# A change to a kernel

A Trainium2 kernel in raw Bass. Each change is traced through the code before it is run; then its result is given, and at the end why.

## The inputs

From the reference program:

~~~python
kernel_name = 'mk_adj_resnorm_d2_adj_r2_a782b7'
_drawn_inputs = setup_inputs
def setup_inputs(seed: int=0):
    np.random.seed(seed)
    _w = jnp.asarray
    def _rec_inputs():
        import jax
        import jax.numpy as jnp
        _gk = jax.random.key(seed)
        x = -0.0002928 + 1 * jax.random.normal(jax.random.fold_in(_gk, 1), (2048, 512), jnp.float32)
        _a = jax.random.bernoulli(jax.random.fold_in(_gk, 2), 0.00390625, (2048, 2048))
        _af = _a.astype(jnp.float32)
        adj = _af
        return (x, adj)
    x, adj = _rec_inputs()
    def _L0_gnn_setup():
        import jax, jax.numpy as jnp
        import numpy as np
        N = 2048
        D_IN = 512
        H = 16
        DH = D_IN // H
        ALPHA = 0.2
        MASK_VAL = -65500.0
        key = jax.random.key(seed)
        ks = jax.random.split(key, 7)
        x = jax.random.normal(ks[0], (N, D_IN), dtype=jnp.float32)
        adj = jax.random.randint(ks[1], (N, N), 0, 2).astype(jnp.float32)
        s = 1.0 / np.sqrt(D_IN)
        W_seq = jax.random.normal(ks[2], (D_IN, D_IN), dtype=jnp.float32) * s
        a1 = jax.random.normal(ks[3], (DH,), dtype=jnp.float32) / np.sqrt(DH)
        a2 = jax.random.normal(ks[4], (DH,), dtype=jnp.float32) / np.sqrt(DH)
        W_out = jax.random.normal(ks[5], (D_IN, D_IN), dtype=jnp.float32) * s
        b_out = jax.random.normal(ks[6], (D_IN,), dtype=jnp.float32) * 0.01
        return {'x': x, 'adj': adj, 'W_seq': W_seq, 'a1': a1, 'a2': a2, 'W_out': W_out, 'b_out': b_out}
    _L0_gnn_all = _L0_gnn_setup()
    _L0_gnn_in = {k: v for k, v in _L0_gnn_all.items() if k in ('W_seq', 'a1', 'a2', 'W_out', 'b_out')}
    del _L0_gnn_all
    def _L1_gnn_setup():
        import jax, jax.numpy as jnp
        import numpy as np
        N = 4096
        D = 512
        def adjacent_mat(adj):
            adj = adj + jnp.eye(adj.shape[0], dtype=adj.dtype)
            deg = jnp.sum(adj, axis=1)
            dinv = jnp.where(deg > 0, deg ** (-0.5), 0.0).astype(adj.dtype)
            return dinv[:, None] * adj * dinv[None, :]
        key = jax.random.key(seed)
        k1, k2 = jax.random.split(key)
        x = jax.random.normal(k1, (N, D), dtype=jnp.float32)
        Coefficient2 = 1e-08 * jnp.ones((N, N), dtype=jnp.float32)
        A = jax.random.uniform(k2, (N, N), dtype=jnp.float32)
        return {'x': x, 'Coefficient2': Coefficient2, 'A': A}
    _L1_gnn_all = _L1_gnn_setup()
    _L1_gnn_in = {k: v for k, v in _L1_gnn_all.items() if k in ()}
    del _L1_gnn_all
    return {'x': x, 'adj': adj, 'L0_gnn_W_seq': _L0_gnn_in['W_seq'], 'L0_gnn_a1': _L0_gnn_in['a1'], 'L0_gnn_a2': _L0_gnn_in['a2'], 'L0_gnn_W_out': _L0_gnn_in['W_out'], 'L0_gnn_b_out': _L0_gnn_in['b_out']}
def setup_inputs(seed=0):
    import zlib
    import numpy as np
    out = dict(_drawn_inputs(seed))
    spreads = {}
    factors = {}
    for name, (base, spread) in spreads.items():
        noise = np.random.default_rng([zlib.crc32(name.encode()), seed]).standard_normal(out[name].shape)
        drawn = base * np.exp(spread * noise) if base else spread * noise
        out[name] = jnp.asarray(drawn.astype(out[name].dtype))
    for name, factor in factors.items():
        out[name] = (out[name] * factor).astype(out[name].dtype)
    return out
~~~

## The kernel

This version passes the check below. Parts that the changes do not touch are left out, as marked.

~~~python
import concourse.bass as bass
from concourse import mybir
from contextlib import ExitStack
N, D, H = 2048, 512, 16
P = 128
NB = N // P
KB = D // P
DH = D // H
C = DH + 1
CH = 512
IPB = 4
NG = NB // IPB
VC = 2 * C
GC = 2 * VC
IW = GC
WIDE = IPB - 1
NACTS = (11, 12)
COMP = 3
FRONT_PIECES = 6
PIECES = 2 * NB + 2
PER_HEAD = 2
NACT0 = 2
NACT1 = 14
LOW = 2.0 ** 11
VLOW = 2.0 ** 7
VSCALE = 64.0
EPS = 1e-5
ALPHA = 0.2
# ... lines 29 to 36 left out
ALU = mybir.AluOpType
ACT = mybir.ActivationFunctionType
AX = mybir.AxisListType
# ... lines 40 to 42 left out
S_SCALE = 2.0 ** -5
STEEP = 2.0 ** 40
QCUTS = [0, 4, 8]
VCUTS = [8, 12, 16]
Q = len(QCUTS) - 1
EARLY = KB - 1
FIRST = 7
WARM = 7
SEQ_BANK = [0, 1, 3, 4, 5, 6, 2] + [b % 2 for b in range(FIRST, NB - 1)] + [2]
SUM_BANK, S_BANK, AB_BANK = 2, 3, 7
RQ = 4
LATE_STAGE = 12
XCUTS = [0, 1, 2, 4, 8, 12, NB]
def build(nc, x, x_turned, adj, adj_turned, w_seq, a1, a2, w_out, b_out, out):
    ctx = ExitStack()
    with ctx:
        def sb(name, shape, dt):
            return ctx.enter_context(nc.sbuf_tensor(name, shape, dt))
        def sem(name):
            return ctx.enter_context(nc.semaphore(name))
        K = 1024
        NST = 4
        adjT = sb("adjT", [P, NB, N], u8)
        S8 = sb("S8", [P, NB, N], u8)
        big = sb("big", [P, 64 * K], u8)
        seq = sb("seq", [P, NB, H, C], fp32)
        rows = sb("rows", [P, 2, N], fp32)
# ... lines 70 to 97 left out
        def stage(b):
            if NST <= b < 2 * NST:
                home, t = ((adjT, 8), (adjT, 12), (S8, 4), (S8, 8))[b - NST]
                return home[:, t:t + 4, :].rearrange("p t n -> p (t n)").bitcast(fp32)
            if b == LATE_STAGE:
                return rows[:, 1, :]
            return big[:, 8 * K * (b % NST):8 * K * (b % NST + 1)].bitcast(fp32)
        def free_at(b):
            if b < 2 * NST or b == LATE_STAGE:
                return 0
            return b - (2 * NST if b < 3 * NST else NST) + 1
        VN = NB * GC
# ... lines 110 to 115 left out
        fill = spare[:, 0:N // 2].bitcast(u8).rearrange("p (c n) -> p c n", c=NG)
        sums16 = spare[:, N // 2:N // 2 + CH]
        wab = spare[:, N:N + 256].bitcast(fp32).rearrange("p (k n) -> p k n", k=KB)
        a12 = spare[:, N + 256:N + 384].bitcast(fp32).rearrange("p (s n) -> p s n", s=2)
        xT = seq[:, :, :, :].rearrange("p b h c -> p b (h c)")[:, :, 0:D].rearrange("p b (k i) -> p b k i", k=KB)
        W = [others[:, 0, :].bitcast(fp32), others[:, 1, :].bitcast(fp32),
             Nm[:, :, :].rearrange("p b c -> p (b c)")[:, 0:D], S8[:, NB - 1, :].bitcast(fp32)]
        wtmp = big[:, 32 * K:48 * K].bitcast(fp32).rearrange("p (s k n) -> p s k n", s=2, k=KB)
        abrow = big[:, 48 * K:50 * K].bitcast(fp32)
        masks = big[:, :].rearrange("p (s b n) -> p s b n", s=2, b=NB)
        z16 = big[:, 0:32 * K].bitcast(fp16).rearrange("p (b s n) -> p b s n", b=NB, s=2)
        r16 = big[:, 32 * K:64 * K].bitcast(fp16).rearrange("p (b s n) -> p b s n", b=NB, s=2)
        WO = big[:, 32 * K:40 * K].bitcast(fp32).rearrange("p (k n) -> p k n", k=KB)
        bias = big[:, 40 * K:42 * K].bitcast(fp32)
        rf = rows[:, :, :].rearrange("p s n -> p (s n)")
        t1 = rf[:, 0:2048].rearrange("p (s n) -> p s n", s=4)
        t2 = rf[:, 2048:3072].rearrange("p (s n) -> p s n", s=2)
# ... lines 133 to 139 left out
        psum = ctx.enter_context(nc.psum_tensor("pb", [P, 8, CH], fp32))
        pb = [psum[:, k, :] for k in range(8)]
        def sums(k, at):
            return bass.AP(psum, (NG * k) * CH + at, [[8 * CH, P], [CH, NG], [IW, IPB], [1, C]])
        def wide_low(k):
            return bass.AP(psum, (NG * k) * CH + VC + C, [[8 * CH, P], [CH, NG], [IW, WIDE], [1, C]])
        def by_bank(t):
            return t.rearrange("p (g i) c -> p g i c", g=NG)
        a_dram = nc.dram_tensor("a_rows", (4, 2 * H, CH), fp32, kind="Internal").ap()
        w_in = [sem(f"w_in{k}") for k in range(KB)]
        a12_in = sem("a12_in")
        bias_in = sem("bias_in")
        x_in = [sem(f"x_in{k}") for k in range(len(XCUTS) - 1)]
        adj_in = [sem(f"adj_in{b}") for b in range(NB)]
        consts = sem("consts")
# ... lines 155 to 160 left out
        seq_ok = sem("seq_ok")
        ab_mm = sem("ab_mm")
        ab_ok = sem("ab_ok")
        near_ok = sem("near_ok")
# ... lines 165 to 174 left out
        abrow_mm = sem("abrow_mm")
        abrow_ok = sem("abrow_ok")
        arow_out = sem("arow_out")
# ... lines 178 to 181 left out
        top_mm = sem("top_mm")
        bmax_ok = sem("bmax_ok")
        e_in = sem("e_in")
        e_ok = sem("e_ok")
        scal_ok = sem("scal_ok")
        first_rows_in = sem("first_rows_in")
        rows_in = [sem(f"rows_in{k}") for k in range(2)]
        act_masked = sem("act_masked")
        dve_cmp = sem("dve_cmp")
        masked = sem("masked")
        first_masked = sem("first_masked")
        built = sem("built")
        weighted_ok = sem("weighted_ok")
# ... lines 195 to 248 left out
        out_v = out.rearrange("(b p) n -> b p n", p=P)
        def load_x(engine, q):
            b0, b1 = XCUTS[q], XCUTS[q + 1]
            engine.dma_start(xT[:, b0:b1, :, :].rearrange("p b k i -> p b (k i)"), x_turned[:, b0:b1, :])\
                  .then_inc(x_in[q], 16)
        def times_a(engine, s, done):
            for k in range(KB):
                engine.tensor_tensor(wtmp[:, s, k, :].rearrange("p (h d) -> p h d", d=DH),
                                     W[k].rearrange("p (h d) -> p h d", d=DH),
                                     a12[:, s, :].unsqueeze(1).broadcast_to((P, H, DH)), ALU.mult).then_inc(done, 1)
        def bank_of(n):
            return (2 * n + 4) % 8
        @block.sync
        def _(sp):
            for k in range(KB):
                sp.dma_start(W[k], w_seq[k * P:(k + 1) * P, :]).then_inc(w_in[k], 16)
            sp.dma_start(a12[:, 0, :], a1.rearrange("(o d) -> o d", o=1).broadcast_to((P, DH))).then_inc(a12_in, 16)
            sp.dma_start(a12[:, 1, :], a2.rearrange("(o d) -> o d", o=1).broadcast_to((P, DH))).then_inc(a12_in, 16)
            def load_near(b):
                if free_at(b):
                    sp.wait_ge(near_ok, free_at(b))
                sp.dma_start(stage(b), near_v[b]).then_inc(adj_in[b], 16)
            load_near(0)
            load_near(1)
            load_x(sp, 4)
            load_near(2)
            load_x(sp, 5)
            for b in range(3, NB):
                load_near(b)
            def load_rows(h, q):
                at = slice(q * CH, (q + 1) * CH)
                sp.dma_start(rows[:, h % 2, at], a_dram[q, h:h + 1, :].broadcast_to((P, CH))).then_inc(rows_in[h % 2], 16)
            sp.wait_ge(near_ok, LATE_STAGE + 1)
            sp.wait_ge(arow_out, 16)
            for q in range(RQ):
                load_rows(1, q)
            for h in range(H - 2):
                if h == 0:
                    sp.wait_ge(first_masked, NG)
                else:
                    sp.wait_ge(masked, NB * h)
                for q in range(RQ):
                    if q:
                        sp.wait_ge(rows_in[h % 2], 16 * (RQ * (h // 2 + h % 2) + q))
                    load_rows(h + 2, q)
            sp.wait_ge(group_done, NG * H)
            for k in range(KB):
                if k:
                    sp.wait_ge(wo_in, 16 * k)
                sp.dma_start(WO[:, k, :], w_out[k * P:(k + 1) * P, :]).then_inc(wo_in, 16)
            sp.wait_ge(wo_in, 16 * KB)
            sp.dma_start(bias, b_out.rearrange("(o d) -> o d", o=1).broadcast_to((P, D))).then_inc(bias_in, 16)
            sp.wait_ge(group_done, NG * (H + 1))
            for b in range(NB):
                if b >= 2:
                    sp.wait_ge(elu_ok, b - 1)
                sp.dma_start(xres[:, b % 2, :], x_v[b]).then_inc(xres_in[b % 2], 16)
            for b in range(NB - 1):
                sp.wait_ge(o_ok, b + 1)
                sp.dma_start(out_v[b], o_sb[:, b % 2, :]).then_inc(out_done[b % 2], 16)
            for c in range(2):
                at = slice(c * (D // 2), (c + 1) * (D // 2))
                sp.wait_ge(o_ok, NB + c)
                sp.dma_start(out_v[NB - 1][:, at], o_sb[:, (NB - 1) % 2, at]).then_inc(out_done[(NB - 1) % 2], 16)
            sp.wait_ge(out_done[0], 16 * (NB // 2))
            sp.wait_ge(out_done[1], 16 * (NB // 2 + 1))
        @block.gpsimd
        def _(pool):
            pool.memset(ident[:, :], 0.0).then_inc(consts, 1)
            pool.memset(chalf[:, :], -0.5).then_inc(consts, 1)
            pool.memset(ones16[:, :], 1.0).then_inc(consts, 1)
            pool.memset(ones8[:, :], 56.0).then_inc(consts, 1)
            pool.memset(adj8[:, :], ADJ8).then_inc(consts, 1)
            pool.wait_ge(consts, 5)
            pool.affine_select(out=ident[:, :], in_=ident[:, :], compare_op=ALU.not_equal, fill=1.0,
                               base=0, pattern=[[-1, P]], channel_multiplier=1).then_inc(consts, 1)
            for k in range(KB):
                pool.wait_ge(w_in[k], 16)
            pool.wait_ge(a12_in, 32)
            times_a(pool, 0, wmul1)
            pool.wait_ge(abrow_ok, 1)
            pool.dma_start(a_dram.rearrange("c s n -> (c s) n"), abrow).then_inc(arow_out, 16)
            pool.wait_ge(arow_out, 16)
            pool.dma_start(rows[:, 0, :].rearrange("p (c n) -> p c n", c=4),
                           a_dram[:, 0:1, :].rearrange("c o n -> o c n").broadcast_to((P, 4, CH))).then_inc(first_rows_in, 16)
            def first_values(before, j0, j1):
                n, nb = before, j1 - j0
                w, t, dst = Wt[:, j0:j1, 0, :], Wt[:, j0:j1, 1, :], vals[:, 0, j0:j1, :]
                for kind in (0, 1):
                    c0 = kind * C
                    pool.wait_ge(built, n)
                    pool.tensor_tensor(w, seq[:, j0:j1, 0, :], vv[:, kind, j0:j1, 0:1].broadcast_to((P, nb, C)),
                                       ALU.mult).then_inc(built, 1)
                    pool.wait_ge(built, n + 1)
                    pool.tensor_scalar(dst[:, :, c0:c0 + C], w, 1.0 / VLOW, None, ALU.mult).then_inc(built, 1)
                    pool.wait_ge(built, n + 2)
                    pool.tensor_scalar(t, dst[:, :, c0:c0 + C], VLOW, None, ALU.mult).then_inc(built, 1)
                    pool.wait_ge(built, n + 3)
                    pool.tensor_tensor(dst[:, :, VC + c0:VC + c0 + C], w, t, ALU.subtract).then_inc(built, 1)
                    n += 4
            pool.wait_ge(scal_ok, 2)
            for q in range(Q):
                j0, j1 = QCUTS[q], QCUTS[q + 1]
                pool.wait_ge(seq_ok, j1)
                pool.memset(seq[:, j0:j1, :, DH:C], 1.0).then_inc(ones_in, 1)
                pool.wait_ge(ones_in, q + 1)
                first_values(8 * q, j0, j1)
            pool.wait_ge(built, 8 * Q)
            pool.sem_inc(first_vals, 1)
            def piece(n):
                last = n - 2 * (NB - 1)
                b, c = min(n // 2, NB - 1), n % 2
                side = near_v if last in (0, 1) else adj_v
                at = slice(c * (N // 2), (c + 1) * (N // 2))
                if last < 0:
                    pool.wait_ge(s_half, b + 1)
                else:
                    pool.wait_ge(s_zero, 1)
                if n:
                    pool.wait_ge(s_both, 16 * n)
                pool.dma_start(S8[:, b, at], side[b][:, at], accum_op=ALU.add).then_inc(s_both, 16)
            def weighted(h):
                pool.wait_ge(vals_ok, h + 1)
                pool.tensor_tensor(Wt[:, :, :, :], seq[:, :, h:h + 1, :].broadcast_to((P, NB, 2, C)),
                                   vv[:, :, :, h:h + 1].rearrange("p k b o -> p b k o").broadcast_to((P, NB, 2, C)),
                                   ALU.mult).then_inc(ahead_ok, 1)
            for n in range(FRONT_PIECES):
                piece(n)
            pool.wait_ge(seq_mm, NB)
            pool.memset(S8[:, NB - 1, :].bitcast(fp32), 0.0).then_inc(s_zero, 1)
            for h in range(2, H):
                weighted(h)
                for n in range(PER_HEAD):
# ... lines 382 to 387 left out
            def less_one(b):
                pool.wait_ge(xres_in[b % 2], 16 * (b // 2 + 1))
                pool.tensor_scalar(xres[:, b % 2, :], xres[:, b % 2, :], -1.0, 1.0, ALU.add, ALU.mult)\
                    .then_inc(less1, 1)
# ... lines 392 to 409 left out
        def _(act):
            def near(b):
                act.wait_ge(adj_in[b], 16)
                act.activation(adjT[:, b, :].bitcast(fp8), stage(b), ACT.Copy, scale=ADJ1,
                               accum_out=rsum[:, b:b + 1], saturate=False).then_inc(near_ok, 1)
            def seq_out(b):
                act.wait_ge(seq_mm, b + 1)
                act.activation(seq[:, b, :, 0:DH], pb[SEQ_BANK[b]][:, :].rearrange("p (h d) -> p h d", h=H),
                               ACT.Copy).then_inc(seq_ok, 1)
            def compare(slot, t, h):
                act.activation(masks[:, slot, t, :].bitcast(i8), rows[:, 1 - slot, :], ACT.Relu,
                               bias=steepb[:, t, bass.ds(h, 1)], scale=STEEP).then_inc(act_masked, 1)
            def late(k, heads):
                act.wait_ge(group_done, (heads + 1) * NG)
                act.wait_ge(joined_ok, heads)
                act.activation(by_bank(Rl[:, :, :]), sums(k, VC), ACT.Copy, scale=1.0 / VLOW).then_inc(low_ok, 1)
            def last_late(k, g):
                act.wait_ge(group_done, H * NG + g + 1)
                act.activation(Rl[:, IPB * g:IPB * (g + 1), :], sums(k, VC)[:, g, :, :], ACT.Copy, scale=1.0 / VLOW)\
                   .then_inc(low_ok, 1)
            for q in range(4):
                load_x(act, q)
            for b in range(5):
                near(b)
            act.wait_ge(abrow_mm, 4)
            act.activation(abrow, pb[AB_BANK][:, :], ACT.Copy).then_inc(abrow_ok, 1)
            for b in range(6):
                seq_out(b)
            near(5)
            seq_out(6)
            act.wait_ge(e_in, 1)
            act.activation(vv[:, 1, :, :], bcol[:, :, :], ACT.Exp).then_inc(e_ok, 1)
            act.activation(vv[:, 0, :, :], bcol[:, :, :], ACT.Exp, scale=ALPHA).then_inc(e_ok, 1)
            act.activation(up[:, :, :], Wt[:, :, 0, 0:H], ACT.Exp, scale=ALPHA - 1.0).then_inc(e_ok, 1)
            seq_out(7)
            near(6)
            near(7)
            seq_out(8)
            act.wait_ge(near_ok, 2 * NST)
            near(8)
            near(9)
            seq_out(9)
            near(10)
            seq_out(10)
            near(11)
# ... lines 455 to 468 left out
            seq_out(14)
            act.wait_ge(first_rows_in, 16)
            act.wait_ge(steep_ok, 1)
            compare(1, 0, 0)
            seq_out(15)
            compare(1, 1, 0)
            act.wait_ge(near_ok, NB)
            def head(h, k, next_rows, nact):
                act.wait_ge(rows_in[(k + 1) % 2], next_rows)
                for t in range(nact):
                    compare(k, t, h + 1)
# ... lines 480 to 489 left out
            def turn(b, count, k0, k1):
                act.wait_ge(h_turned, count)
                if b >= 2:
                    act.wait_ge(o_mm, b - 1)
                act.activation(hT[:, b % 2, k0:k1, :],
                               pb[b % 2][:, k0 * P:k1 * P].rearrange("p (k n) -> p k n", k=k1 - k0),
                               ACT.Copy).then_inc(hT_ok, 1)
            def expo(b):
                act.wait_ge(t_ok, b + 1)
                if b >= 2:
                    act.wait_ge(res_ok, b - 1)
                act.activation(t2[:, b % 2, :], t1[:, b % 4, :], ACT.Exp).then_inc(ex_ok, 1)
            def norm(b):
                s = b % 4
                act.wait_ge(shift_ok, b + 1)
                act.activation(x1[:, b, :], t1[:, s, :], ACT.Identity, bias=shift[:, s:s + 1],
                               scale=rstd[:, s:s + 1]).then_inc(x1_ok, 1)
            def z_high(b):
                act.wait_ge(x1_ok, b + 1)
                act.activation(z16[:, b, 0, :], x1[:, b, :], ACT.Copy, scale=dinv[:, b:b + 1]).then_inc(z_hi_ok, 1)
            def lowpart(n, dst):
                act.wait_ge(lo32_ok, n + 1)
                act.activation(dst, t3[:, n % 2, :], ACT.Copy, scale=LOW).then_inc(part_ok, 1)
# ... lines 513 to 526 left out
            def lowsum(n):
                act.wait_ge(p2_mm_low, n + 1)
                if n >= 2:
                    act.wait_ge(p2_sum, n - 1)
                act.activation(t2[:, n % 2, :], pb[bank_of(n) + 1][:, :], ACT.Copy, scale=1.0 / LOW)\
                   .then_inc(p2_low, 1)
# ... lines 533 to 538 left out
        def _(dve):
# ... lines 540 to 542 left out
            for k in range(KB):
                dve.wait_ge(w_in[k], 16)
            dve.wait_ge(a12_in, 32)
            times_a(dve, 1, wmul)
            for s, product in ((1, wmul), (0, wmul1)):
# ... lines 548 to 553 left out
            dve.tensor_scalar(ident_s[:, :], ident[:, :], S_SCALE, None, ALU.mult, saturate=False).then_inc(consts, 1)
            dve.tensor_copy(pick[:, :, :], ident[:, 0:P:2 * H].unsqueeze(2).broadcast_to((P, 4, P))).then_inc(consts, 1)
            dve.wait_ge(consts, 9)
            def maximum():
                ab_v = pb[AB_BANK][:, :].rearrange("p (m c s h) -> p c m s h", m=4, c=4, s=2)
                dve.wait_ge(ab_mm, 1)
                dve.tensor_copy(up[:, :, :].rearrange("p (c m) h -> p c m h", c=4), ab_v[:, :, :, 0, :]).then_inc(ab_ok, 1)
                dve.tensor_copy(bcol[:, :, :].rearrange("p (c m) h -> p c m h", c=4), ab_v[:, :, :, 1, :]).then_inc(ab_ok, 1)
                dve.wait_ge(ab_ok, 2)
                dve.tensor_reduce(bmaxp[:, :], bcol[:, :, :].rearrange("p b h -> p h b"), axis=AX.X,
                                  op=ALU.max).then_inc(bmax_p, 1)
                dve.tensor_scalar(negb[:, :, :], bcol[:, :, :], -1.0, None, ALU.mult).then_inc(prep, 2)
            def top_of():
                dve.wait_ge(top_turned, 1)
                dve.tensor_reduce(top[:, 0:1], pb[AB_BANK][0:H, 0:P], axis=AX.X, op=ALU.max).then_inc(top_ok, 1)
                dve.wait_ge(top_ok, 1)
                dve.tensor_scalar(top[:, 1:1 + H], ident[0:H, 0:H], top[:, 0:1], None, ALU.mult).then_inc(top_ok, 1)
            def less_max():
                dve.wait_ge(top_mm, 1)
                dve.tensor_copy(bmax[:, :], pb[AB_BANK][:, P:P + H]).then_inc(bmax_ok, 1)
                dve.wait_ge(bmax_ok, 1)
                bm = bmax[:, :].unsqueeze(1).broadcast_to((P, NB, H))
                dve.wait_ge(prep, 2)
                dve.tensor_tensor(bcol[:, :, :], bcol[:, :, :], bm, ALU.subtract).then_inc(prep, 1)
                dve.tensor_tensor(Wt[:, :, 0, 0:H], up[:, :, :], bm, ALU.add).then_inc(prep, 1)
                dve.wait_ge(prep, 4)
                dve.tensor_scalar(Wt[:, :, 0, 0:H], Wt[:, :, 0, 0:H], 0.0, None, ALU.max).then_inc(e_in, 1)
            def own_compare(slot, t, h):
                dve.tensor_scalar(masks[:, slot, t, :], rows[:, 1 - slot, :], negb[:, t, bass.ds(h, 1)],
                                  MASK8, ALU.is_gt, ALU.mult).then_inc(dve_cmp, 1)
            def cut(slot, t0, t1):
                m = masks[:, slot, t0:t1, :].bitcast(u32)
                dve.tensor_tensor(m, m, adjT[:, t0:t1, :].bitcast(u32), ALU.bitwise_and).then_inc(masked, t1 - t0)
            def whole_rows(t0, t1):
                for t in range(t0, t1):
                    own_compare(1, t, 0)
            def half_sums(b0, b1):
                for b in range(b0, b1):
                    dve.wait_ge(near_ok, b + 1)
                    dve.tensor_scalar(S8[:, b, :].bitcast(u16), adjT[:, b, :].bitcast(u16), 3, 0x0101,
                                      ALU.logical_shift_right, ALU.bitwise_and).then_inc(s_half, 1)
            def filled(c):
                at = slice(c * CH, (c + 1) * CH)
                a = adjT[:, :, at].bitcast(u32)
                dve.wait_ge(fill_ok, c + 1)
                dve.tensor_tensor(a, a, fill[:, c, :].bitcast(u32).unsqueeze(1).broadcast_to((P, NB, CH // 4)),
                                  ALU.bitwise_or).then_inc(near_full, 1)
            def first_cut(c):
                at = slice(c * CH, (c + 1) * CH)
                m = masks[:, 1, :, at].bitcast(u32)
                dve.wait_ge(near_full, c + 1)
                dve.tensor_tensor(m, m, adjT[:, :, at].bitcast(u32), ALU.bitwise_and).then_inc(first_masked, 1)
            def last_values(n):
                b0, b1 = VCUTS[n], VCUTS[n + 1]
                dve.wait_ge(seq_ok, b1)
                dve.memset(seq[:, b0:b1, :, DH:C], 1.0).then_inc(last_ones, 1)
                dve.wait_ge(last_ones, n + 1)
                w, hi = Wt[:, b0:b1, :, :], vals[:, 0, b0:b1, 0:VC]
                dve.tensor_tensor(w, seq[:, b0:b1, 0:1, :].broadcast_to((P, b1 - b0, 2, C)),
                                  vv[:, :, b0:b1, 0:1].rearrange("p k b o -> p b k o").broadcast_to((P, b1 - b0, 2, C)),
                                  ALU.mult).then_inc(weighted_ok, 1)
                dve.wait_ge(weighted_ok, n + 1)
                dve.tensor_scalar(hi, w.rearrange("p b k c -> p b (k c)"), 1.0 / VLOW, None, ALU.mult).then_inc(high_ok, 1)
                dve.wait_ge(high_ok, n + 1)
                dve.scalar_tensor_tensor(vals[:, 0, b0:b1, VC:GC], hi, -VLOW, w.rearrange("p b k c -> p b (k c)"),
                                         ALU.mult, ALU.add).then_inc(vals_ok, 1)
            maximum()
            top_of()
            less_max()
            half_sums(0, 4)
            dve.wait_ge(e_ok, 3)
            dve.tensor_scalar(steepb[:, :, :], negb[:, :, :], -STEEP, None, ALU.mult).then_inc(steep_ok, 1)
            for kind, sign in ((0, -1.0), (1, 1.0)):
                dve.tensor_scalar(vv[:, kind, :, :], vv[:, kind, :, :], sign * VSCALE * VLOW, None,
                                  ALU.mult).then_inc(scal_ok, 1)
            dve.wait_ge(first_rows_in, 16)
            whole_rows(NACT0, NB)
            dve.wait_ge(near_ok, 2 * NST)
            half_sums(4, 12)
            last_values(0)
            half_sums(12, NB - 1)
            dve.wait_ge(s_half, NB - 1)
            dve.wait_ge(near_ok, NB)
            filled(0)
            filled(1)
# ... lines 639 to 653 left out
            def acts_of(h):
                return NACTS[h % 2] if h else NACT1
            def acts_to(h):
                return NACT0 + sum(acts_of(g) for g in range(h))
            def cmps_to(h):
                return NB - NACT0 + sum(NB - acts_of(g) for g in range(h))
            def both_cuts(slot, h, s):
                nact, acts, cmps = acts_of(h), acts_to(h), cmps_to(h)
                own_compare(slot, nact + s, h + 1)
                dve.wait_ge(act_masked, acts + s + 1)
                cut(slot, s, s + 1)
                dve.wait_ge(dve_cmp, cmps + s + 1)
                cut(slot, nact + s, nact + s + 1)
            def act_cut(slot, h, t0, t1):
                dve.wait_ge(act_masked, acts_to(h) + t1)
                cut(slot, t0, t1)
            def other_tiles(slot, h, cuts):
                dve.wait_ge(masked, NB * h + cuts)
                dve.wait_ge(others_read, h)
                dve.tensor_tensor(others[:, :, :].bitcast(u32), masks[:, slot, 0:COMP - 1, :].bitcast(u32),
                                  adjT[:, 0:COMP - 1, :].bitcast(u32), ALU.bitwise_xor).then_inc(others_ok, 1)
                dve.tensor_tensor(third.bitcast(u32), masks[:, slot, COMP - 1, :].bitcast(u32),
                                  adjT[:, COMP - 1, :].bitcast(u32), ALU.bitwise_xor).then_inc(others_ok, 1)
            def weighted(h):
                dve.tensor_tensor(Wt[:, :, :, :], seq[:, :, bass.ds(h, 1), :].broadcast_to((P, NB, 2, C)),
                                  vv[:, :, :, bass.ds(h, 1)].rearrange("p k b o -> p b k o").broadcast_to((P, NB, 2, C)),
                                  ALU.mult).then_inc(weighted_ok, 1)
            def high(slot, heads):
                dve.tensor_scalar(vals[:, slot, :, 0:VC], Wt[:, :, :, :].rearrange("p b k c -> p b (k c)"), 1.0 / VLOW,
                                  None, ALU.mult).then_inc(high_ok, 1)
            def rest(slot, heads):
                dve.wait_ge(high_ok, heads + 2)
                dve.scalar_tensor_tensor(vals[:, slot, :, VC:GC], vals[:, slot, :, 0:VC], -VLOW,
                                         Wt[:, :, :, :].rearrange("p b k c -> p b (k c)"),
      ALU.mult, ALU.add).then_inc(vals_ok, 1)
            def joined(k, heads):
                dve.wait_ge(group_done, (heads + 1) * NG)
                dve.wait_ge(low_ok, heads)
                dve.wait_ge(hid_ok, heads)
                dve.tensor_tensor(by_bank(Nm[:, :, :]), sums(k, 0), by_bank(Rl[:, :, :]), ALU.add).then_inc(joined_ok, 1)
            def scaled(h, heads):
                dve.wait_ge(joined_ok, heads + 1)
                dve.tensor_tensor(Nm[:, :, :], Nm[:, :, :], up[:, :, bass.ds(h, 1)].broadcast_to((P, NB, C)),
                                  ALU.mult).then_inc(scaled_ok, 1)
            def lows(k, heads):
                dve.wait_ge(scaled_ok, heads)
                for i in range(WIDE):
                    part = by_bank(Nm[:, :, :])[:, :, i, :]
                    dve.scalar_tensor_tensor(part, wide_low(k)[:, :, i, :], 1.0 / VLOW, part, ALU.mult, ALU.add)\
                       .then_inc(low_read, 1)
            def whole(k, heads):
                dve.wait_ge(low_read, WIDE * heads)
                dve.tensor_tensor(by_bank(Nm[:, :, :]), sums(k, C), by_bank(Nm[:, :, :]), ALU.add).then_inc(banks_read, 1)
            def inverse(heads):
                dve.wait_ge(banks_read, heads + 2)
                dve.reciprocal(recip[:, :], Nm[:, :, DH]).then_inc(recip_ok, 1)
            def divided(h, heads):
                dve.wait_ge(recip_ok, heads)
                dve.tensor_tensor(hid[:, :, bass.ds(h * DH, DH)], Nm[:, :, 0:DH],
                                  recip[:, :].unsqueeze(2).broadcast_to((P, NB, DH)), ALU.mult).then_inc(hid_ok, 1)
            def values(h, slot, made):
                weighted(h)
                dve.wait_ge(weighted_ok, 3)
                high(slot, made)
                rest(slot, made)
            def finish_and_values(h, heads, slot):
                dve.wait_ge(vals_ok, heads + 1)
                joined(slot, heads - 1)
                dve.wait_ge(ahead_ok, h)
                high(slot, heads)
                scaled(h - 1, heads - 1)
                rest(slot, heads)
                lows(slot, heads - 1)
                whole(slot, heads - 1)
                inverse(heads - 1)
                divided(h - 1, heads - 1)
# ... lines 730 to 744 left out
            dve.wait_ge(vals_ok, 2)
            dve.wait_ge(near_ok, NB)
            values(1, 1, 1)
            head(0)
# ... lines 749 to 784 left out
            dve.wait_ge(last_ok, NG)
            dve.reciprocal(recip[:, :], Nm[:, :, DH]).then_inc(last_recip, 1)
            dve.wait_ge(last_recip, 1)
            dve.tensor_tensor(hid[:, :, (H - 1) * DH:H * DH], Nm[:, :, 0:DH],
                              recip[:, :].unsqueeze(2).broadcast_to((P, NB, DH)), ALU.mult).then_inc(hid_ok, 1)
            def lin(b):
                dve.wait_ge(o_mm, b + 1)
                dve.tensor_tensor(t1[:, b % 4, :], pb[2 + b % 2][:, :], bias, ALU.add).then_inc(t_ok, 1)
            def stat(n, src):
                dve.wait_ge(mv_ok, n)
                dve.bn_stats(stats[:, n % 2, :], src).then_inc(st_ok, 1)
                dve.wait_ge(st_ok, n + 1)
                if n >= 4:
                    dve.wait_ge(rstd_ok, n - 3)
                dve.bn_aggr(mv[:, n % 4, :], stats[:, n % 2, :]).then_inc(mv_ok, 1)
            def elu(b):
                t, e = t1[:, b % 4, :], t2[:, b % 2, :]
                dve.wait_ge(ex_ok, b + 1)
                dve.wait_ge(less1, b + 1)
                dve.scalar_tensor_tensor(e, e, 1.0, xres[:, b % 2, :], ALU.min, ALU.add).then_inc(elu_ok, 1)
                dve.wait_ge(elu_ok, b + 1)
                dve.scalar_tensor_tensor(t, t, 0.0, e, ALU.max, ALU.add).then_inc(res_ok, 1)
                dve.wait_ge(res_ok, b + 1)
                stat(b, t)
            def left_over(n, src, scal, high):
                if n >= 2:
                    dve.wait_ge(part_ok, n - 1)
                dve.scalar_tensor_tensor(t3[:, n % 2, :], src, scal, high, ALU.mult, ALU.subtract)\
                   .then_inc(lo32_ok, 1)
            def z_low(b):
                dve.wait_ge(z_hi_ok, b + 1)
                left_over(b, x1[:, b, :], dinv[:, b:b + 1], z16[:, b, 0, :])
# ... lines 817 to 826 left out
            def total(n):
                dve.wait_ge(p2_low, n + 1)
                dve.wait_ge(p2_mm, n + 1)
                dve.tensor_tensor(t1[:, n % 4, :], pb[bank_of(n)][:, :], t2[:, n % 2, :], ALU.add)\
                   .then_inc(p2_sum, 1)
                dve.wait_ge(p2_sum, n + 1)
# ... lines 833 to 837 left out
            def scale_out(b):
                n = NB + b
                dve.wait_ge(rstd_ok, n + 1)
                if b >= 2:
                    dve.wait_ge(out_done[b % 2], 16 * (b // 2))
                dve.tensor_scalar(o_sb[:, b % 2, :], t1[:, n % 4, :], mv[:, n % 4, 0:1],
                                  rstd[:, n % 4:n % 4 + 1], ALU.subtract, ALU.mult).then_inc(o_ok, 1)
# ... lines 845 to 884 left out
        def _(pe):
            i8m = ident8[:, :]
            pe.sem_inc(group_done, NG)
            def project(b, k0, k1):
                bank = pb[SEQ_BANK[b]]
                if k0 == 0 and b in XCUTS and b < FIRST:
                    pe.wait_ge(x_in[XCUTS.index(b)], 16)
                if k0 == 0 and b >= FIRST:
                    pe.wait_ge(seq_ok, 2 if b < FIRST + 2 else b - 1)
                for k in range(k0, k1):
                    if b == 0:
                        pe.wait_ge(w_in[k], 16)
                    last = pe.matmul(bank[:, :], xT[:, b, k, :], W[k], start=(k == 0), stop=(k == KB - 1))
                if k1 == KB:
                    last.then_inc(seq_mm, 1)
            def add_rows(b0, b1):
                pe.wait_ge(near_ok, b1)
                for b in range(b0, b1):
                    for c in range(4):
                        last = pe.matmul(pb[SUM_BANK][2 * H * c:2 * H * (c + 1), :], ones8[:, :].bitcast(fp8),
                                         adjT[:, b, c * CH:(c + 1) * CH].bitcast(fp8), start=(b == 0), stop=(b == NB - 1))
                        if b == NB - 1:
                            last.then_inc(sums_mm, 1)
# ... lines 908 to 916 left out
            for k in range(KB):
                for c in range(4):
                    last = pe.matmul(pb[AB_BANK][2 * H * c:2 * H * (c + 1), :], wab[:, k, :], xT[:, 4 * c:4 * c + 4, k, :],
                                     start=(k == 0), stop=(k == KB - 1))
                    if k == KB - 1:
                        last.then_inc(abrow_mm, 1)
            project(6, 0, 2)
            pe.wait_ge(consts, 9)
            pe.wait_ge(abrow_ok, 1)
            for m in range(4):
                last = pe.matmul(pb[AB_BANK][:, m * P:(m + 1) * P], abrow[:, m * P:(m + 1) * P], ident[:, :],
                                 start=True, stop=True)
            last.then_inc(ab_mm, 1)
            project(6, 2, KB)
            pe.wait_ge(ab_ok, 2)
            pe.wait_ge(bmax_p, 1)
            pe.transpose(pb[AB_BANK][0:H, 0:P], bmaxp[:, :], ident[:, :]).then_inc(top_turned, 1)
            project(7, 0, 2)
            pe.wait_ge(top_ok, 2)
            pe.matmul(pb[AB_BANK][:, P:P + H], ones16[:, :], top[:, 1:1 + H], start=True, stop=True).then_inc(top_mm, 1)
            project(7, 2, KB)
            project(8, 0, KB)
            pe.wait_ge(seq_ok, FIRST)
            add_rows(0, 4)
            project(9, 0, KB)
            project(10, 0, KB)
            project(11, 0, KB)
            add_rows(4, 8)
            project(12, 0, KB)
            project(13, 0, KB)
            add_rows(8, 12)
            add_rows(12, NB - 1)
            project(14, 0, 1)
            add_rows(NB - 1, NB)
            project(14, 1, 3)
            pe.wait_ge(sums_ok, 1)
            pe.wait_ge(seq_ok, FIRST)
            for c in range(4):
                pe.matmul(pb[S_BANK + c][:, :], pick[:, c, :], sums16, start=True, stop=True).then_inc(fill_mm, 1)
            project(14, 3, KB)
            project(15, 0, KB)
            pe.wait_ge(bmax_ok, 1)
            for m in range(4):
# ... lines 960 to 962 left out
            def gate(bank, clear):
                pe.matmul(bank[:, CH - 1:CH], adjT[:, 0, 0:2 * P].bitcast(fp16), adjT[:, 0, 0:2].bitcast(fp16),
                          start=clear, stop=True, skip_group_check=True)
            def one_kind(k, jb, kind):
                return vals[:, k, jb, 0:GC].rearrange("p (s k c) -> p s k c", s=2, k=2)[:, :, kind, :]
            def sums_of(k, ib, kind):
                return bass.AP(psum, (NG * k + ib // IPB) * CH + (ib % IPB) * IW + kind * C, [[8 * CH, P], [VC, 2], [1, C]])
            def slopes(k, g, j0, j1):
                for ib in range(IPB * g, IPB * (g + 1)):
                    for jb in range(j0, j1):
                        pe.matmul(sums_of(k, ib, 0), adjT[:, jb, ib * P:(ib + 1) * P].bitcast(fp8), one_kind(k, jb, 0),
                                  start=False, stop=False, skip_group_check=True)
            def first_slopes():
                j1 = VCUTS[1]
                pe.wait_ge(banks_read, 1)
                pe.wait_ge(first_vals, 1)
                pe.wait_ge(vals_ok, 1)
                pe.wait_ge(seq_ok, NB - 1)
                for g in (0, 1):
                    pe.wait_ge(near_full, g + 1)
                    gate(pb[g], True)
                    slopes(0, g, 0, j1)
                pe.wait_ge(vals_ok, 2)
                pe.wait_ge(seq_ok, NB)
                for g in (0, 1):
                    slopes(0, g, j1, NB)
                for g in (2, 3):
                    pe.wait_ge(near_full, g + 1)
                    gate(pb[g], True)
                    slopes(0, g, 0, NB)
# ... lines 993 to 1045 left out
            def turn_h(b, k0, k1):
                for k in range(k0, k1):
                    last = pe.transpose(pb[b % 2][:, k * P:(k + 1) * P], hid[:, b, k * P:(k + 1) * P], ident[:, :])
                last.then_inc(h_turned, 1)
            def project_out(b, k0, k1):
                for k in range(k0, k1):
                    last = pe.matmul(pb[2 + b % 2][:, :], hT[:, b % 2, k, :], WO[:, k, :],
                                     start=(k == 0), stop=(k == KB - 1))
                if k1 == KB:
                    last.then_inc(o_mm, 1)
            pe.wait_ge(banks_read, 2 + (H - 1))
            pe.wait_ge(hid_ok, 1 + EARLY * P // DH)
            for b in range(2):
                turn_h(b, 0, EARLY)
# ... lines 1060 to 1074 left out
            def term(n, s, jb, left, right):
                b = n % NB
                last = pe.matmul(pb[bank_of(n) + s][:, :], left[:, jb, b * P:(b + 1) * P].bitcast(fp8),
                                 right[:, jb, s, :], start=(jb == 0), stop=(jb == NB - 1))
                if jb == NB - 1:
                    last.then_inc(p2_mm if s == 0 else p2_mm_low, 1)
            def together(n, count, left, right, ready):
                if n >= 3:
                    pe.wait_ge(p2_sum, n - 4 + count)
                for jb in range(NB):
                    pe.wait_ge(part_ok, ready + jb + 1)
                    for m in range(n, n + count):
                        term(m, 1, jb, left, right)
                        term(m, 0, jb, left, right)
            def product(n, left, right):
                if n >= 4:
                    pe.wait_ge(p2_sum, n - 3)
                for s in (1, 0):
                    for jb in range(NB):
                        term(n, s, jb, left, right)
            def last_product(n, left, right):
                b = n % NB
                pe.wait_ge(p2_sum, n - 3)
                for jb in range(NB):
                    term(n, 1, jb, left, right)
                for c in range(2):
                    at = slice(c * (D // 2), (c + 1) * (D // 2))
                    pe.wait_ge(p2_sum, n - 3 + c)
                    for jb in range(NB):
                        last = pe.matmul(pb[bank_of(n + c)][:, at], left[:, jb, b * P:(b + 1) * P].bitcast(fp8), right[:, jb, 0, at],
                                         start=(jb == 0), stop=(jb == NB - 1))
                    last.then_inc(p2_mm, 1)
# ... lines 1107 to 1116 left out
_INS = ["x", "adj", "L0_gnn_W_seq", "L0_gnn_a1", "L0_gnn_a2", "L0_gnn_W_out", "L0_gnn_b_out"]
def kernel(**inputs):
# ... lines 1119 to 1124 left out
    for name in _INS:
        a = _np.ascontiguousarray(inputs[name])
        arrays[f"in_{name}"] = a
        args.append(nc.dram_tensor(f"in_{name}", a.shape, _mybir.dt.from_np(a.dtype), kind="ExternalInput").ap())
    out = nc.dram_tensor("out_0", (N, D), fp32, kind="ExternalOutput").ap()
    turned = _np.ascontiguousarray(arrays["in_x"].reshape(NB, P, KB, P).transpose(3, 0, 2, 1)).reshape(P, NB, D)
    arrays["in_x_turned"] = turned
    args.insert(1, nc.dram_tensor("in_x_turned", turned.shape, fp32, kind="ExternalInput").ap())
    near = _np.ascontiguousarray(_np.asarray(inputs["adj"]).T)
    arrays["in_adj_turned"] = near
    args.insert(3, nc.dram_tensor("in_adj_turned", near.shape, fp32, kind="ExternalInput").ap())
# ... lines 1136 to 1139 left out
~~~

## The check

Each version is built for the chip and then run in the instruction-level simulator with its race detector on. The run must end, and the outputs must be finite and agree with the reference within bounds. A version can fail by a data race, a semaphore race, a deadlock, NaN or inf, wrong values, a read of memory that it has not written, or a refusal by the build. The simulator fills memory that was never written with NaN and refuses most reads of bytes that still belong to an earlier tile.

## Change 1, to the kernel above

~~~diff
--- before.py
+++ after.py
@@ -52,6 +52,7 @@
 SUM_BANK, S_BANK, AB_BANK = 2, 3, 7
 RQ = 4
 LATE_STAGE = 12
+TURN_FIRST = 6
 XCUTS = [0, 1, 2, 4, 8, 12, NB]
 def build(nc, x, x_turned, adj, adj_turned, w_seq, a1, a2, w_out, b_out, out):
     ctx = ExitStack()
@@ -145,6 +146,7 @@
             return bass.AP(psum, (NG * k) * CH + VC + C, [[8 * CH, P], [CH, NG], [IW, WIDE], [1, C]])
         def by_bank(t):
             return t.rearrange("p (g i) c -> p g i c", g=NG)
+        a_first = nc.dram_tensor("a_first", (4, CH), fp32, kind="Internal").ap()
         a_dram = nc.dram_tensor("a_rows", (4, 2 * H, CH), fp32, kind="Internal").ap()
         w_in = [sem(f"w_in{k}") for k in range(KB)]
         a12_in = sem("a12_in")
@@ -185,6 +187,8 @@
         e_ok = sem("e_ok")
         scal_ok = sem("scal_ok")
         first_rows_in = sem("first_rows_in")
+        first_row_out = sem("first_row_out")
+        seq_first = sem("seq_first")
         rows_in = [sem(f"rows_in{k}") for k in range(2)]
         act_masked = sem("act_masked")
         dve_cmp = sem("dve_cmp")
@@ -256,14 +260,16 @@
                 engine.tensor_tensor(wtmp[:, s, k, :].rearrange("p (h d) -> p h d", d=DH),
                                      W[k].rearrange("p (h d) -> p h d", d=DH),
                                      a12[:, s, :].unsqueeze(1).broadcast_to((P, H, DH)), ALU.mult).then_inc(done, 1)
+        def seq_done(engine, n):
+            engine.wait_ge(seq_first, min(n, TURN_FIRST))
+            if n > TURN_FIRST:
+                engine.wait_ge(seq_ok, n - TURN_FIRST)
         def bank_of(n):
             return (2 * n + 4) % 8
         @block.sync
         def _(sp):
             for k in range(KB):
                 sp.dma_start(W[k], w_seq[k * P:(k + 1) * P, :]).then_inc(w_in[k], 16)
-            sp.dma_start(a12[:, 0, :], a1.rearrange("(o d) -> o d", o=1).broadcast_to((P, DH))).then_inc(a12_in, 16)
-            sp.dma_start(a12[:, 1, :], a2.rearrange("(o d) -> o d", o=1).broadcast_to((P, DH))).then_inc(a12_in, 16)
             def load_near(b):
                 if free_at(b):
                     sp.wait_ge(near_ok, free_at(b))
@@ -273,7 +279,12 @@
             load_x(sp, 4)
             load_near(2)
             load_x(sp, 5)
-            for b in range(3, NB):
+            for b in range(3, 9):
+                load_near(b)
+            sp.wait_ge(first_row_out, 16)
+            sp.dma_start(rows[:, 0, :], a_first.rearrange("(o c) n -> o (c n)", o=1).broadcast_to((P, N)))\
+              .then_inc(first_rows_in, 16)
+            for b in range(9, NB):
                 load_near(b)
             def load_rows(h, q):
                 at = slice(q * CH, (q + 1) * CH)
@@ -314,6 +325,8 @@
             sp.wait_ge(out_done[1], 16 * (NB // 2 + 1))
         @block.gpsimd
         def _(pool):
+            pool.dma_start(a12[:, 0, :], a1.rearrange("(o d) -> o d", o=1).broadcast_to((P, DH))).then_inc(a12_in, 16)
+            pool.dma_start(a12[:, 1, :], a2.rearrange("(o d) -> o d", o=1).broadcast_to((P, DH))).then_inc(a12_in, 16)
             pool.memset(ident[:, :], 0.0).then_inc(consts, 1)
             pool.memset(chalf[:, :], -0.5).then_inc(consts, 1)
             pool.memset(ones16[:, :], 1.0).then_inc(consts, 1)
@@ -328,9 +341,6 @@
             times_a(pool, 0, wmul1)
             pool.wait_ge(abrow_ok, 1)
             pool.dma_start(a_dram.rearrange("c s n -> (c s) n"), abrow).then_inc(arow_out, 16)
-            pool.wait_ge(arow_out, 16)
-            pool.dma_start(rows[:, 0, :].rearrange("p (c n) -> p c n", c=4),
-                           a_dram[:, 0:1, :].rearrange("c o n -> o c n").broadcast_to((P, 4, CH))).then_inc(first_rows_in, 16)
             def first_values(before, j0, j1):
                 n, nb = before, j1 - j0
                 w, t, dst = Wt[:, j0:j1, 0, :], Wt[:, j0:j1, 1, :], vals[:, 0, j0:j1, :]
@@ -349,7 +359,7 @@
             pool.wait_ge(scal_ok, 2)
             for q in range(Q):
                 j0, j1 = QCUTS[q], QCUTS[q + 1]
-                pool.wait_ge(seq_ok, j1)
+                seq_done(pool, j1)
                 pool.memset(seq[:, j0:j1, :, DH:C], 1.0).then_inc(ones_in, 1)
                 pool.wait_ge(ones_in, q + 1)
                 first_values(8 * q, j0, j1)
@@ -372,6 +382,7 @@
                 pool.tensor_tensor(Wt[:, :, :, :], seq[:, :, h:h + 1, :].broadcast_to((P, NB, 2, C)),
                                    vv[:, :, :, h:h + 1].rearrange("p k b o -> p b k o").broadcast_to((P, NB, 2, C)),
                                    ALU.mult).then_inc(ahead_ok, 1)
+            pool.wait_ge(near_ok, NB)
             for n in range(FRONT_PIECES):
                 piece(n)
             pool.wait_ge(seq_mm, NB)
@@ -433,16 +444,16 @@
                 near(b)
             act.wait_ge(abrow_mm, 4)
             act.activation(abrow, pb[AB_BANK][:, :], ACT.Copy).then_inc(abrow_ok, 1)
-            for b in range(6):
-                seq_out(b)
+            act.wait_ge(abrow_ok, 1)
+            act.dma_start(a_first, abrow[0:P:2 * H, :]).then_inc(first_row_out, 16)
             near(5)
+            near(6)
             seq_out(6)
             act.wait_ge(e_in, 1)
             act.activation(vv[:, 1, :, :], bcol[:, :, :], ACT.Exp).then_inc(e_ok, 1)
             act.activation(vv[:, 0, :, :], bcol[:, :, :], ACT.Exp, scale=ALPHA).then_inc(e_ok, 1)
             act.activation(up[:, :, :], Wt[:, :, 0, 0:H], ACT.Exp, scale=ALPHA - 1.0).then_inc(e_ok, 1)
             seq_out(7)
-            near(6)
             near(7)
             seq_out(8)
             act.wait_ge(near_ok, 2 * NST)
@@ -605,7 +616,7 @@
                 dve.tensor_tensor(m, m, adjT[:, :, at].bitcast(u32), ALU.bitwise_and).then_inc(first_masked, 1)
             def last_values(n):
                 b0, b1 = VCUTS[n], VCUTS[n + 1]
-                dve.wait_ge(seq_ok, b1)
+                seq_done(dve, b1)
                 dve.memset(seq[:, b0:b1, :, DH:C], 1.0).then_inc(last_ones, 1)
                 dve.wait_ge(last_ones, n + 1)
                 w, hi = Wt[:, b0:b1, :, :], vals[:, 0, b0:b1, 0:VC]
@@ -617,9 +628,16 @@
                 dve.wait_ge(high_ok, n + 1)
                 dve.scalar_tensor_tensor(vals[:, 0, b0:b1, VC:GC], hi, -VLOW, w.rearrange("p b k c -> p b (k c)"),
                                          ALU.mult, ALU.add).then_inc(vals_ok, 1)
+            def first_seq(b):
+                dve.tensor_copy(seq[:, b, :, 0:DH], pb[SEQ_BANK[b]][:, :].rearrange("p (h d) -> p h d", h=H))\
+                   .then_inc(seq_first, 1)
+            dve.wait_ge(abrow_mm, 4)
+            for b in range(TURN_FIRST - 1):
+                first_seq(b)
             maximum()
             top_of()
             less_max()
+            first_seq(TURN_FIRST - 1)
             half_sums(0, 4)
             dve.wait_ge(e_ok, 3)
             dve.tensor_scalar(steepb[:, :, :], negb[:, :, :], -STEEP, None, ALU.mult).then_inc(steep_ok, 1)
@@ -890,7 +908,7 @@
                 if k0 == 0 and b in XCUTS and b < FIRST:
                     pe.wait_ge(x_in[XCUTS.index(b)], 16)
                 if k0 == 0 and b >= FIRST:
-                    pe.wait_ge(seq_ok, 2 if b < FIRST + 2 else b - 1)
+                    seq_done(pe, 2 if b < FIRST + 2 else b - 1)
                 for k in range(k0, k1):
                     if b == 0:
                         pe.wait_ge(w_in[k], 16)
@@ -936,7 +954,7 @@
             pe.matmul(pb[AB_BANK][:, P:P + H], ones16[:, :], top[:, 1:1 + H], start=True, stop=True).then_inc(top_mm, 1)
             project(7, 2, KB)
             project(8, 0, KB)
-            pe.wait_ge(seq_ok, FIRST)
+            seq_done(pe, FIRST)
             add_rows(0, 4)
             project(9, 0, KB)
             project(10, 0, KB)
@@ -950,7 +968,7 @@
             add_rows(NB - 1, NB)
             project(14, 1, 3)
             pe.wait_ge(sums_ok, 1)
-            pe.wait_ge(seq_ok, FIRST)
+            seq_done(pe, FIRST)
             for c in range(4):
                 pe.matmul(pb[S_BANK + c][:, :], pick[:, c, :], sums16, start=True, stop=True).then_inc(fill_mm, 1)
             project(14, 3, KB)
@@ -977,13 +995,13 @@
                 pe.wait_ge(banks_read, 1)
                 pe.wait_ge(first_vals, 1)
                 pe.wait_ge(vals_ok, 1)
-                pe.wait_ge(seq_ok, NB - 1)
+                seq_done(pe, NB - 1)
                 for g in (0, 1):
                     pe.wait_ge(near_full, g + 1)
                     gate(pb[g], True)
                     slopes(0, g, 0, j1)
                 pe.wait_ge(vals_ok, 2)
-                pe.wait_ge(seq_ok, NB)
+                seq_done(pe, NB)
                 for g in (0, 1):
                     slopes(0, g, j1, NB)
                 for g in (2, 3):
~~~

### Trace

1. The diff in order, no judgement.
 - `TURN_FIRST = 6`; DRAM tensor `a_first` (4, 512); semaphores `first_row_out` and `seq_first`.
 - `seq_done(engine, n)` waits for `seq_first` and, above 6, for `seq_ok` at n-6.
 - SP loses the two `a12` loads; after `load_near(8)` it waits for `first_row_out` and loads `rows[:, 0, :]` from `a_first`, raising `first_rows_in`.
 - Pool gains the `a12` loads and loses `pool.wait_ge(arow_out, 16)` with its load of `rows[:, 0, :]`. It uses `seq_done` for the ones, and waits for `near_ok` at 16 before the pieces.
 - ACT loses `seq_out(0..5)`; it waits for `abrow_ok`, writes `a_first` by DMA, and runs `near(6)` before `seq_out(6)`.
 - DVE gains `first_seq(0..4)` before `maximum()` and `first_seq(5)` after `less_max()`; `last_values` uses `seq_done`.
 - PE waits on `seq_ok` become `seq_done`.

2. `a12` loads. Both readers keep `wait_ge(a12_in, 32)`. Two DMAs give 16 each, so 32 needs both. Moving them to Pool changes neither the destination nor the count. `spare` holds `a12`, `wab`, `fill` and `sums16` in separate column ranges from N/2 on, and the new loads are the first instructions of Pool. Nothing earlier writes there in the printed lines.

3. `seq_done` counts. `seq_first` reaches 6 from six DVE copies. ACT now does `seq_out(6..15)`, so `seq_ok` reaches 10. For n=2 the wait is `seq_first` >= 2. For n=7 it is 6 and `seq_ok` >= 1, block 6. For n=12 it is 6 and 6, block 11. For n=16 it is 6 and 10. Each semaphore has a single incrementing engine in order. The counts agree with the blocks they name.

4. Does `first_seq(b)` overwrite `xT` while PE still reads it? `xT` lies on `seq`. DVE waits for `abrow_mm` at 4, raised by the last AB matmuls; the AB matmuls together read all of `xT`. The projection of blocks 0 to 5 must precede them for the PSUM read to be valid; lines 908 to 916 are left out, but `project(6, 0, 2)` follows the AB loop directly. The Trainium skill's TensorE page states that matmuls start and complete in program order, so `abrow_mm` would cover earlier projections. Blocks of `seq` are 528 floats apart per partition and both views use the same block index, so block b's write stays off block 6's `xT`.

5. PSUM banks. `SEQ_BANK` gives banks 0, 1, 3, 4, 5, 6, 2 for blocks 0 to 6. `project(7)` writes bank 1 and `project(8)` bank 0, each after `seq_first` >= 2, when blocks 0 and 1 were copied. `project(9)` needs n=8, that is `seq_ok` >= 2, block 7 out of bank 1. DVE reads bank 6 in `first_seq(5)` and the `fill` matmuls write banks 3 to 6 after `seq_done(pe, 7)`, which includes `seq_first` 6. Bank 2 is read by `seq_out(6)` before `add_rows`. The banks are held apart.

6. Can a cycle arise? PE at `project(7, 0, 2)` needs two DVE copies, which need only `abrow_mm`. DVE in `top_of` needs `top_turned`, issued before `project(7)`. ACT runs `near(5)`, `near(6)`: loads 5 and 6 have `free_at` 0. SP reaches the new wait after loading 8, whose gate is `near_ok` >= 1, met by ACT's `near(0)`. `first_row_out` needs `abrow_mm`, which depends on no load after 8. Load 9 needs `near_ok` 2. Pool's new wait for `near_ok` 16 follows `first_vals`; the printed near steps need nothing that Pool does afterwards. Part of ACT's tail, lines 455 to 468, is left out. No cycle shows.

7. New ACT DMA. `abrow[0:P:2 * H, :]` takes partitions 0, 32, 64, 96, four rows of 512, matching `a_first`. Partition 32c is row 0 of chunk c, equal to the former `a_dram[:, 0:1, :]`. It steps partitions only in dim 0, is fp32 to fp32, and is HWDGE. It waits for `abrow_ok`, so the activation has landed. SP then waits for the full 16 before reading `a_first`. `rows[:, 0, :]` gets column c*512+n from chunk c, the same layout as before. `stage(12)` is `rows[:, 1, :]`, a separate half.

8. The removed block had `pool.wait_ge(arow_out, 16)`. Whom did it serve besides the DRAM read? The old chain was: the `a_dram` DMA has finished reading `abrow`, then `first_rows_in`, then its waiters. The new `first_rows_in` follows `first_row_out` only. `pool.dma_start(a_dram..., abrow).then_inc(arow_out, 16)` still reads all of `abrow`, which is `big[:, 48 * K:50 * K]`.

9. Who writes those bytes next? `masks` views `big` as 2 slots of 16 tiles of 2048 bytes. Slot 1 begins at 32K, and tile 8 is at 32K + 8*2K = 48K, ending at 50K: exactly `abrow`. DVE does `dve.wait_ge(first_rows_in, 16)` and then `whole_rows(NACT0, NB)`, tiles 2 to 15 of slot 1. First trip t=2 writes 36K, a middle trip t=8 writes 48K to 50K, the last writes 62K.

10. Does another wait order that write after Pool's DMA? DVE's earlier waits in the printed stretch are `ab_mm`, `ab_ok`, `top_turned`, `top_ok`, `top_mm`, `prep`, `near_ok` up to 4, `e_ok` 3 and `first_rows_in`. They trace to PE, ACT, DVE and the SP load. None comes from `arow_out`. The only printed wait left on it is SP's, after `near_ok` 13 and after the `first_rows_in` load. The left-out DVE lines 540 to 553 come before `ab_mm`, and `arow_out` is not in their printed neighbours. ACT's own DMA is finished by `first_row_out`, but it is a different DMA. The DMA page says that nothing orders DMAs across the 16 engines and that the ordering a kernel author has is the completion semaphore; `first_row_out` belongs to a different DMA on a different queue and here says nothing about `arow_out`.

11. The PE reads of `abrow` are safe: `ab_mm` follows them and DVE waits for it. The `wtmp` bytes at 32K to 48K are consumed before `abrow_mm`, since the `wab` path feeds those matmuls. `rows` loads for head 1 still wait for `arow_out`, so `a_dram` itself is read safely.

12. Weighing. The waits, banks, counts and new DMA operands hold. What fails is the write of mask tile 8 over `abrow` with Pool's DMA read unordered against it. The missing order exists on every schedule, although in time the DMA would probably finish first, so values would likely be right and a race report is the expected failure. The forecast is a data race in SBUF.

Verdict before the run: it fails with a data race (chance of passing: 10 in 100).

### Result

The version failed with a data race.

~~~text
RaceCondition: Single-core race (core 0)
WRITE(big) without proper synchronization with prior op READ(big) that updates arow_out to 16, but this WRITE only waited on arow_out >= 0. The prior op is SDMA packets on SWDGE queue 0 (qPoolDynamic) engines 0,1,2,3,4,5,6,7,8,9,10,11,12,13,14,15 (#2 on engine 0).
Prior Instruction I-301 :  PL DMACopy wait:S[abrow_ok]>=1 out=[dt.float32@a_rows_set:[[512, 128], [1, 512]]] in=[dt.float32@big_set+12288:[[16384, 128], [1, 512]]] queue=qPoolDynamic mode=Copy oob_is_err=True cce_op=AluOpType.bypass single_packet=False ant_dge_precooked=False  update:S[arow_out]+=16
Current Instruction I-1398 : DVE TensorScalarPtr out=[dt.uint8@big_set+49152:[[65536, 128], [1, 2048]]] in=[dt.float32@rows_set:[[4096, 128], [1, 2048]], dt.float32@negb_set+128:[[256, 128], [1, 1]], 8] op0=AluOpType.is_gt reverse0=False op1=AluOpType.mult reverse1=False apply_transpose=False is_tensor_scalar_addr=False is_scalar_tensor_tensor=False is_tensor_tensor_scan=False negate_second_output=False  update:S[dve_cmp]++1
~~~

## Trying a fix

Steps 8 to 10 found it. I-301 is Pool's `a_dram` DMA reading `abrow`, with `arow_out` += 16; I-1398 is `own_compare` at byte 49152 = 48K, mask tile 8 of slot 1. DVE waited for `arow_out` >= 0 where it needs 16.

~~~diff
--- before.py
+++ after.py
@@ -646,4 +646,5 @@
                                   ALU.mult).then_inc(scal_ok, 1)
             dve.wait_ge(first_rows_in, 16)
+            dve.wait_ge(arow_out, 16)
             whole_rows(NACT0, NB)
             dve.wait_ge(near_ok, 2 * NST)
~~~

DVE now holds `whole_rows` until all 16 increments of Pool's DMA have arrived, so its read of `abrow` is finished before tile 8 is written. ACT's two first tiles end at 36K, clear of `abrow`. The DMA needs only `abrow_ok` and earlier Pool work, none of it behind `whole_rows`, so no cycle is added. A second race in left-out lines, hidden by the first, remains the main risk. Chance of passing: 88 in 100.

The patched version passed the check.

The run confirms the missing wait and that no second race lay behind it; a chip run was not made. The patch cures the fault: the write to tile 8 follows Pool's read. It gives up an overlap, since DVE's tiles 2 to 7 wait too and DVE again depends on the `a_dram` DMA, while ACT's `compare` does not. The wait could stand inside `whole_rows`, just before t=8.

## Why change 1 failed

The message reports the missing order, and the rule behind it rests on the Trainium skill's DMA page: the completion of a DMA on one queue does not show that a DMA on another queue has finished, unless its issuer had waited for that one before issuing it. Here the order can come from the completion semaphore of Pool's DMA, waited on directly or through a chain of waits. Before the change, Pool's own wait stood between its DMA out of `abrow` and the load that raised `first_rows_in`, so DVE's one wait covered both.

A chip could be harmed too: a late SWDGE read would put mask bytes into `a_rows`, which feeds the heads from 1 on. The usual timing probably hides it; not run.

The trace in hindsight. The forecast before the run was right, and by the real cause. Steps 8 to 10 decided it.

Step 2 is false in "in separate column ranges from N/2 on": `fill` is `spare[:, 0:N // 2]`, columns 0 to 1023. `a12` at 2304 to 2431 is still separate from it.

Step 10 is false in "DVE's earlier waits in the printed stretch are": its list omits `abrow_mm` 4, `bmax_ok` 1, `consts` 9, `w_in` and `a12_in`. None of them follows `arow_out`, so the finding stands. Step 10 is also false in calling DVE lines 540 to 553 left out: lines 543 to 547, with the waits for `w_in` and `a12_in`, are printed.

Steps 4, 10 and 11 lean partly on left-out lines: the early projections, the DVE lines before `maximum()`, and the making of `wab`. The failing result settles the doubt of step 10 about a hidden wait. Step 12's likely right values are a guess.

To carry over. When a wait and a DMA are removed from a chain and another source raises the same semaphore, list every buffer whose reads the old chain had also finished. Check that each later writer of those bytes is still ordered after those reads. For an engine's write after a DMA's read, a wait on that DMA's completion gives the order, whether the writer waits itself or waits on something that follows such a wait, as `first_rows_in` did before the change.
